# Attention values path: last two heads' values from one stacked hi/lo weight, zero-padded transposed rows, and a direct SBUF-to-SBUF spread into the block-diagonal operand

A Trainium2 kernel in raw Bass, reviewed for correctness before it was run.

## The reference

~~~python
import numpy as np
import jax
import jax.numpy as jnp
def _softmax(x, axis=-1):
    return jax.nn.softmax(x, axis=axis)
def _gelu(x):
    return jax.nn.gelu(x, approximate=True)
def _silu(x):
    return jax.nn.silu(x)
def _sigmoid(x):
    return jax.nn.sigmoid(x)
def _layernorm(x, axis=-1, eps=1e-5):
    m = jnp.mean(x, axis=axis, keepdims=True)
    v = jnp.var(x, axis=axis, keepdims=True)
    return (x - m) / jnp.sqrt(v + eps)
def _scatter_add(tgt, idx, src, axis=0):
    return tgt.at[idx].add(src)
def _segment_sum(src, seg, n):
    return jax.ops.segment_sum(src, seg, n)
kernel_name = 'mk_conv_seq_d1_conv_nchw192_cba063'
def setup_inputs(seed: int = 0):
    np.random.seed(seed)
    _w = jnp.asarray
    def _rec_inputs():
        import jax
        import jax.numpy as jnp
        _gk = jax.random.key(seed)
        x = 7.572e-06 + 1 * jax.random.normal(jax.random.fold_in(_gk, 1), (16, 192, 56, 56), jnp.float32)
        return x
    x = _rec_inputs()
    def _L0_conv_setup():
        import jax, jax.numpy as jnp
        import numpy as np
        DIM = 192
        WIN = 7
        HEADS = 6
        SHIFT = 3
        HID = 4 * DIM
        def _ln(x, w, b, eps=1e-05):
            m = jnp.mean(x, axis=-1, keepdims=True)
            v = jnp.var(x, axis=-1, keepdims=True)
            return (x - m) * jax.lax.rsqrt(v + eps) * w + b
        key = jax.random.key(seed)
        ks = jax.random.split(key, 8)
        B, C, H, W = (16, DIM, 56, 56)
        s = lambda k, shape, fan: jax.random.normal(k, shape, jnp.float32) * (1.0 / np.sqrt(fan))
        return {'x': jax.random.normal(ks[0], (B, C, H, W), jnp.float32), 'norm1_w': jnp.ones((C,), jnp.float32), 'norm1_b': jnp.zeros((C,), jnp.float32), 'qkv_w': s(ks[1], (3 * C, C), C), 'qkv_b': jnp.zeros((3 * C,), jnp.float32), 'proj_w': s(ks[2], (C, C), C), 'proj_b': jnp.zeros((C,), jnp.float32), 'norm2_w': jnp.ones((C,), jnp.float32), 'norm2_b': jnp.zeros((C,), jnp.float32), 'fc1_w': s(ks[3], (HID, C), C), 'fc1_b': jnp.zeros((HID,), jnp.float32), 'fc2_w': s(ks[4], (C, HID), HID), 'fc2_b': jnp.zeros((C,), jnp.float32)}
    _L0_conv_all = _L0_conv_setup()
    _L0_conv_in = {k: v for k, v in _L0_conv_all.items() if k in ('norm1_w', 'norm1_b', 'qkv_w', 'qkv_b', 'proj_w', 'proj_b', 'norm2_w', 'norm2_b', 'fc1_w', 'fc1_b', 'fc2_w', 'fc2_b', )}
    del _L0_conv_all
    return {
        "x": x,
        "L0_conv_norm1_w": _L0_conv_in["norm1_w"],
        "L0_conv_norm1_b": _L0_conv_in["norm1_b"],
        "L0_conv_qkv_w": _L0_conv_in["qkv_w"],
        "L0_conv_qkv_b": _L0_conv_in["qkv_b"],
        "L0_conv_proj_w": _L0_conv_in["proj_w"],
        "L0_conv_proj_b": _L0_conv_in["proj_b"],
        "L0_conv_norm2_w": _L0_conv_in["norm2_w"],
        "L0_conv_norm2_b": _L0_conv_in["norm2_b"],
        "L0_conv_fc1_w": _L0_conv_in["fc1_w"],
        "L0_conv_fc1_b": _L0_conv_in["fc1_b"],
        "L0_conv_fc2_w": _L0_conv_in["fc2_w"],
        "L0_conv_fc2_b": _L0_conv_in["fc2_b"],
    }
def reference(x, L0_conv_norm1_w, L0_conv_norm1_b, L0_conv_qkv_w, L0_conv_qkv_b, L0_conv_proj_w, L0_conv_proj_b, L0_conv_norm2_w, L0_conv_norm2_b, L0_conv_fc1_w, L0_conv_fc1_b, L0_conv_fc2_w, L0_conv_fc2_b):
    import jax
    import jax.numpy as jnp
    def _L0_conv_ref(x, norm1_w, norm1_b, qkv_w, qkv_b, proj_w, proj_b, norm2_w, norm2_b, fc1_w, fc1_b, fc2_w, fc2_b):
        import jax, jax.numpy as jnp
        import numpy as np
        DIM = 192
        WIN = 7
        HEADS = 6
        SHIFT = 3
        HID = 4 * DIM
        def _ln(x, w, b, eps=1e-05):
            m = jnp.mean(x, axis=-1, keepdims=True)
            v = jnp.var(x, axis=-1, keepdims=True)
            return (x - m) * jax.lax.rsqrt(v + eps) * w + b
        B, C, H, W = x.shape
        shift = SHIFT if H > WIN and W > WIN else 0
        shortcut = x
        xl = jnp.transpose(x, (0, 2, 3, 1))
        xl = _ln(xl, norm1_w, norm1_b)
        if shift > 0:
            xl = jnp.roll(xl, shift=(-shift, -shift), axis=(1, 2))
        nH, nW = (H // WIN, W // WIN)
        xw = xl.reshape(B, nH, WIN, nW, WIN, C)
        xw = jnp.transpose(xw, (0, 1, 3, 2, 4, 5)).reshape(-1, WIN * WIN, C)
        Bw, N, _ = xw.shape
        dh = C // HEADS
        qkv = jnp.einsum('bnc,oc->bno', xw, qkv_w) + qkv_b
        qkv = qkv.reshape(Bw, N, 3, HEADS, dh)
        q, k, v = (qkv[:, :, 0], qkv[:, :, 1], qkv[:, :, 2])
        scale = dh ** (-0.5)
        attn = jnp.einsum('bnhd,bmhd->bhnm', q, k) * scale
        attn = jax.nn.softmax(attn, axis=-1)
        out = jnp.einsum('bhnm,bmhd->bnhd', attn, v).reshape(Bw, N, C)
        out = jnp.einsum('bnc,oc->bno', out, proj_w) + proj_b
        xl = out.reshape(B, nH, nW, WIN, WIN, C)
        xl = jnp.transpose(xl, (0, 1, 3, 2, 4, 5)).reshape(B, H, W, C)
        if shift > 0:
            xl = jnp.roll(xl, shift=(shift, shift), axis=(1, 2))
        xl = _ln(xl, norm2_w, norm2_b)
        h = jnp.einsum('bhwc,oc->bhwo', xl, fc1_w) + fc1_b
        h = jax.nn.gelu(h, approximate=False)
        h = jnp.einsum('bhwo,co->bhwc', h, fc2_w) + fc2_b
        return jnp.transpose(h, (0, 3, 1, 2)) + shortcut
    def _gn(v, G=32, eps=1e-5):
        B_, C_, H_, W_ = v.shape
        g = v.reshape(B_, G, C_ // G, H_, W_)
        m = jnp.mean(g, axis=(2, 3, 4), keepdims=True)
        s = jnp.var(g, axis=(2, 3, 4), keepdims=True)
        return ((g - m) / jnp.sqrt(s + eps)).reshape(v.shape)
    def _ln_c(v, eps=1e-6):
        m = jnp.mean(v, axis=1, keepdims=True)
        s = jnp.var(v, axis=1, keepdims=True)
        return (v - m) / jnp.sqrt(s + eps)
    def _ln_t(v, eps=1e-5):
        m = jnp.mean(v, axis=-1, keepdims=True)
        s = jnp.var(v, axis=-1, keepdims=True)
        return (v - m) / jnp.sqrt(s + eps)
    def _to_tokens(v):
        B_, C_, H_, W_ = v.shape
        return v.reshape(B_, C_, H_ * W_).transpose(0, 2, 1)
    def _from_tokens(t, like):
        B_, C_, H_, W_ = like.shape
        return t.transpose(0, 2, 1).reshape(B_, C_, H_, W_)
    x = _L0_conv_ref(x, L0_conv_norm1_w, L0_conv_norm1_b, L0_conv_qkv_w, L0_conv_qkv_b, L0_conv_proj_w, L0_conv_proj_b, L0_conv_norm2_w, L0_conv_norm2_b, L0_conv_fc1_w, L0_conv_fc1_b, L0_conv_fc2_w, L0_conv_fc2_b)
    return x
_drawn_inputs = setup_inputs
def setup_inputs(seed=0):
    import zlib
    import numpy as np
    out = dict(_drawn_inputs(seed))
    spreads = {'L0_conv_norm1_w': (1.0, 0.2),
     'L0_conv_norm1_b': (0.0, 0.1),
     'L0_conv_qkv_b': (0.0, 0.1),
     'L0_conv_proj_b': (0.0, 0.1),
     'L0_conv_norm2_w': (1.0, 0.2),
     'L0_conv_norm2_b': (0.0, 0.1),
     'L0_conv_fc1_b': (0.0, 0.1),
     'L0_conv_fc2_b': (0.0, 0.1)}
    factors = {}
    for name, (base, spread) in spreads.items():
        noise = np.random.default_rng([zlib.crc32(name.encode()), seed]).standard_normal(out[name].shape)
        drawn = base * np.exp(spread * noise) if base else spread * noise
        out[name] = jnp.asarray(drawn.astype(out[name].dtype))
    for name, factor in factors.items():
        out[name] = (out[name] * factor).astype(out[name].dtype)
    return out
~~~

## The kernel before

This version passed the check below.

Parts that the change does not touch are left out, as marked.

~~~python
import itertools
import numpy as np
import concourse.bass as bass
from concourse import mybir
from contextlib import ExitStack
F32 = mybir.dt.float32
F32R = mybir.dt.float32r
ALU = mybir.AluOpType
ACT = mybir.ActivationFunctionType
AX = mybir.AxisListType
B, C, H, W = 16, 192, 56, 56
WIN, SHIFT, HEADS = 7, 3, 6
DH = C // HEADS
HID = 4 * C
N = WIN * WIN
NW = W // WIN
T = NW * N
UPB = H // WIN
UNITS = B * UPB
CM = 128
CR = C - CM
MT = HID // 128
HB = 3
PAIRS = NW // 2
TP = 2 * N
ROW = -(-T // 16) * 16
PAIR_ROW = -(-TP // 16) * 16
WP = 64
KP = WP + N
SLOTS = UPB
AHEAD = SLOTS - 1
XG = 3
SCALE = float(DH) ** -0.5
EPS = 1e-5
PA = 4 * W - SHIFT
PB = T - SHIFT
SMALL = 16 * 6
REST = 16 * (4 + MT)
BANK_USES = [("vt", 0, 5, 0), ("qkv", 4, 7, 0), ("vt", 1, 6, 0), ("fc1", 0, 4, 3), ("fc1", 1, 1, 3),
# ... lines 40 to 44 left out
BANK_OF = {(n, i): b for n, i, b, lag in BANK_USES}
LAGS = 7
# ... lines 47 to 51 left out
        n, i, lag = own[(at - back) % len(own)]
        ago = own[at][2] - (lag + (back - at + len(own) - 1) // len(own))
        if not isinstance(u, int) or 0 <= u + ago < UNITS:
            return n, i, ago
    return None
QKV_COLS = [(2 * C, CM), (2 * C + CM, CR), (0, CM), (C, CM), (CM, CR), (C + CM, CR)]
QKV_TILES = [(0, 128), (128, 64), (192, 128), (320, 128), (448, 128)]
QKV_READS = {4: 6, 3: 8, 2: 10}
QK_COPIES = 10
VMOVES = 16 * 4
def nth(unit, per_unit, i):
    return unit * per_unit + (i + 1)
def swin_block_program(nc, x, n1w, n1b, qkv_wt, qkv_b, proj_wt, proj_b, n2w, n2b,
                       fc1_wt, fc1_b, fc2_wt, fc2_b, out):
    ctx = ExitStack()
    with ctx:
        def sb(name, shape, dt=F32):
            return ctx.enter_context(nc.sbuf_tensor(name, shape, dt))
        def sem(name):
            return ctx.enter_context(nc.semaphore(name))
# ... lines 72 to 81 left out
        qr_rows = sb("qr", [128, PAIRS, PAIR_ROW])
        kr_rows = sb("kr", [128, PAIRS, PAIR_ROW])
        qm, km, qr, kr = (t[:, :, 0:TP] for t in (qm_rows, km_rows, qr_rows, kr_rows))
        half = sb("half", [128, PAIRS])
        eps = sb("eps", [128, PAIRS])
        NQ, NF = 3 * C, HID
        wq = [sb(f"wq_{p}", [128, NQ], F32R) for p in ("mh", "ml", "rh", "rl")]
        wp = [sb(f"wp_{p}", [128, CR + C], F32R) for p in ("mh", "ml", "rh", "rl")]
        w1 = [sb(f"w1_{p}", [128, NF], F32R) for p in ("mh", "ml", "rh", "rl")]
        w2h = sb("w2h", [128, MT, C], F32R)
        w2l = sb("w2l", [128, MT, CM], F32R)
        w2r = sb("w2r", [128, MT, 128], F32R)
        bq = sb("bq", [128, 5])
        pb = sb("pb", [1, CR + C])
        pb_hi = sb("pb_hi", [1, CR + C], F32R)
        b1 = sb("b1", [128, MT])
        b2 = sb("b2", [128, 2])
        raw_q = [sb(f"raw_q_{p}", [128, NQ]) for p in ("m", "r")]
        raw_p = [sb(f"raw_p_{p}", [128, CR + C]) for p in ("m", "r")]
# ... lines 101 to 106 left out
        LP = (96 + T % 128, TP)
# ... lines 108 to 111 left out
        xn = sb("xn", [TP, 2, 2 * C])
        xg = sb("xg", [128, XG, C // 32, 128])
        xtok = sb("xtok", [128, PAIRS, C])
        bc = sb("bc", [128, 2, T, 2])
        ym1 = sb("ym1", [128, T])
        yr1 = sb("yr1", [CR, T])
        spread_out = nc.dram_tensor("mean_rstd", [2, T, 2], F32)
        half_k = sb("half_k", [128, 2])
        bk = sb("bk", [128, 2])
        vbd = sb("vbd", [128, 2, NW, 3, WP])
        vt_m = sb("vt_m", [128, 2, NW, 2, DH])
        vt_r = sb("vt_r", [CR, 2, NW, 2, DH])
        by_token = nc.dram_tensor("values_by_token", [2, C, NW, 2, DH], F32)
        pr = sb("pr", [TP, PAIRS, HEADS * WP])
        mx = sb("mx", [TP, PAIRS, HEADS])
        sm = sb("sm", [TP, PAIRS, HEADS])
        rc = sb("rc", [TP, PAIRS, HEADS])
        pt = sb("pt", [KP, PAIRS, 3, TP])
        yl = sb("yl", [CR, T])
        yr = sb("yr", [CR, T])
        psum = ctx.enter_context(nc.psum_tensor("psum", [128, 8, 512], F32))
        HI_LO = {"x1": [p.rearrange("p (a b d) -> p a b d", a=NW, b=WIN) for p in x1]}
        for name, parts in (("x2", x2), ("o", o)):
            HI_LO[name] = [p[:, :] for p in parts]
        def bank(name, i):
            return psum[:, BANK_OF[name, i], :]
        s_raw = [sem(f"raw_loaded_{i}") for i in range(4)]
# ... lines 139 to 161 left out
        s_stats = [sem(f"bn_stats_done_{i}") for i in range(2)]
        s_mv = [sem(f"mean_var_done_{i}") for i in range(2)]
        s_ve = [sem(f"var_eps_done_{i}") for i in range(2)]
        s_rs = [sem(f"rstd_done_{i}") for i in range(2)]
        s_norm = sem("normalised")
        s_hi = {n: sem(f"hi_{n}") for n in ("x1", "x2", "o")}
        s_lo = {n: sem(f"lo_{n}") for n in ("x1", "x2", "o")}
        s_qkv = sem("qkv_in_sbuf")
        s_vt = sem("values_by_token")
        s_vd = sem("values_in_dram")
        s_vbd = [sem(f"vbd_ready_{i}") for i in range(2)]
        s_mx = sem("row_max")
        s_sub = sem("max_subtracted")
        s_exp = sem("exp_done")
        s_sum = sem("row_sum")
        s_rec = sem("sum_reciprocal")
        s_prob = sem("probabilities")
        s_ptc = sem("pt_in_sbuf")
        s_gelu = sem("gelu_done")
# ... lines 181 to 225 left out
        def evicted(name, i, m):
            ps = (ym1, yr1)[i][:, :] if name == "x1" else bank(name, i)[0:m, 0:T]
            return ps.rearrange("p (r w c) -> p w r c", r=WIN, w=NW) if name == "x1" else ps
        def five(ps, w, c0, m, act):
            wmh, wml, wrh, wrl = w
            xh, xl, xrr = act
# ... lines 232 to 235 left out
            return nc.tensor.matmul(ps, wrl[:, c0:c0 + m], xrr, start=False, stop=True)
        def five_tokens(ps, w, act, c0=0, last=None):
            wmh, wml, wrh, wrl = w
            xh, xl, xrr = act
# ... lines 240 to 243 left out
            return nc.tensor.matmul(ps, xrr if last is None else last, wrl[:, c0:c0 + C], start=False, stop=True)
        def x2_half(s, r0):
            return x2[2][r0:r0 + CR, :].rearrange("p (a b) -> p a b", a=WIN)[:, :, W // 2 * s:W // 2 * (s + 1)]
        def x2_half_psum(s):
# ... lines 248 to 252 left out
        spare_0, spare_1 = list(first_use)[-2:]
        def qkv_columns():
            ends = list(itertools.accumulate(m for _, m in QKV_COLS))
            return [(z - m, c0, m) for z, (c0, m) in zip(ends, QKV_COLS)]
        def norm_vector(eng, vec, cols, loaded):
            eng.dma_start(nwb[:, cols:cols + 1], vec[0:CM].rearrange("(p a) -> p a", a=1)).then_inc(loaded, 16)
            for h in range(2):
                eng.dma_start(nwb[h * CR:(h + 1) * CR, cols + 1:cols + 2],
                              vec[CM:C].rearrange("(p a) -> p a", a=1)).then_inc(loaded, 16)
        def o_rest(t, r0, wi):
            return t[r0:r0 + CR, :].rearrange("p (j i n) -> p i j n", i=2, n=N)[:, wi]
        def o_rest_psum(wi):
            return bank("o", 1)[CR * wi:CR * wi + CR, 0:PAIRS * N].rearrange("p (j n) -> p j n", n=N)
        block = ctx.enter_context(nc.Block())
        @block.sync
        def _(sp):
            def load(b, i):
                if not (isinstance(b, int) and b == 0):
                    sp.wait_ge(s_st[i], b * transfers(i))
                for px, n, at in runs(i):
                    sp.dma_start(xt[:, i, 0, at:at + n], xf[b, 0:CM, px:px + n]).then_inc(s_x[i], 16)
                    sp.dma_start(xt[0:CR, i, 1, at:at + n], xf[b, CM:C, px:px + n]).then_inc(s_x[i], 16)
            def load_groups(u):
                s_ = u % XG
# ... lines 277 to 294 left out
            def store(b, i):
                sp.wait_ge(s_ym, b * UPB + (i + 1))
                sp.wait_ge(s_or, b * UPB + (i + 1))
                for px, n, at in runs(i):
                    sp.dma_start(of[b, 0:CM, px:px + n], xt[:, i, 0, at:at + n]).then_inc(s_st[i], 16)
                    sp.dma_start(of[b, CM:C, px:px + n], xt[0:CR, i, 1, at:at + n]).then_inc(s_st[i], 16)
            load_groups(0)
            for at, c0, m in qkv_columns():
                sp.dma_start(raw_q[0][:, at:at + m], qkv_wt[0:CM, c0:c0 + m]).then_inc(s_raw[0], 16)
            load(0, 0)
            load_groups(1)
# ... lines 306 to 310 left out
                sp.dma_start(raw_p[0][:, d0:d0 + m], proj_wt[0:CM, c0:c0 + m]).then_inc(s_raw[1], 16)
                for h in range(2):
                    sp.dma_start(raw_p[1][h * CR:(h + 1) * CR, d0:d0 + m], proj_wt[CM:C, c0:c0 + m]).then_inc(s_raw[1], 16)
            for m in range(MT):
                sp.dma_start(b1[:, m:m + 1], fc1_b[m * 128:(m + 1) * 128].rearrange("(p a) -> p a", a=1)).then_inc(s_rest, 16)
            sp.dma_start(pb[:, 0:CR], proj_b[CM:C].rearrange("(a c) -> a c", a=1)).then_inc(s_rest, 16)
            sp.dma_start(pb[:, CR:CR + C], proj_b.rearrange("(a c) -> a c", a=1)).then_inc(s_rest, 16)
            sp.dma_start(b2[:, 0:1], fc2_b[0:CM].rearrange("(p a) -> p a", a=1)).then_inc(s_rest, 16)
            sp.dma_start(b2[0:CR, 1:2], fc2_b[CM:C].rearrange("(p a) -> p a", a=1)).then_inc(s_rest, 16)
            def values_to_dram(u):
                sp.wait_ge(s_vt, nth(u, 2, 1))
                if u > 1:
                    sp.wait_ge(s_vbd[u % 2], 16 * 4 * (u // 2))
                sp.dma_start(by_token[u % 2, 0:CM], vt_m[:, u % 2]).then_inc(s_vd, 16)
                sp.dma_start(by_token[u % 2, CM:C], vt_r[:, u % 2]).then_inc(s_vd, 16)
            def spread(u):
                sp.wait_ge(s_vd, 16 * 2 * (u + 1))
                if u > 1:
                    sp.wait_ge(s_pe["o"], nth(u - 2, 1, 0))
                of_pair = by_token[u % 2].rearrange("(p e t) w b d -> e b t w p d", p=3, e=2)
                for e in range(2):
                    dst = vbd[:, u % 2, :, :, DH * e:DH * e + DH]
                    sp.dma_start(dst[WP * e:WP * e + DH], of_pair[e, 0]).then_inc(s_vbd[u % 2], 16)
                    sp.dma_start(dst[WP * e + DH:WP * e + N], of_pair[e, 1, 2 * DH - N:DH]).then_inc(s_vbd[u % 2], 16)
            for t in range(UNITS + 7):
                if t < UNITS:
                    if t > 2:
                        load_groups(t)
                    if 1 < t < AHEAD:
                        load(0, t)
                if 0 <= t - 2 < UNITS:
                    if t - 2 > 0:
                        stats_in(t - 2)
                if 0 <= t - 4 < UNITS:
                    spread(t - 4)
                if 0 <= t - 1 < UNITS:
                    if t - 1 > 0:
                        stats_out(t - 1)
                if 0 <= t - 3 < UNITS:
                    values_to_dram(t - 3)
                if 0 <= t - 7 < UNITS:
                    store((t - 7) // UPB, (t - 7) % UPB)
                    if t - 7 + AHEAD < UNITS:
                        load((t - 7 + AHEAD) // UPB, (t - 7 + AHEAD) % UPB)
            for i in range(SLOTS):
                sp.wait_ge(s_st[i], B * transfers(i))
        def steps(step):
            for t in range(UNITS + LAGS):
                step(t, t % SLOTS, t // SLOTS)
# ... lines 360 to 362 left out
        def _(pe):
            pe.wait_ge(s_id, 2)
            def claim(u, parts, *data):
                latest = {id(done): (done, 0, per, n) for done, per, n in data}
                for name, i in parts:
                    if u == 0 and (name, i) == first_use[spare_0]:
                        pe.wait_ge(s_bias, 2)
                    if u == 0 and (name, i) == first_use[spare_1]:
                        pe.wait_ge(s_bias, 3)
                    use = use_before(name, i, u)
                    if use is not None:
                        done, back, per, n = last_read(*use)
                        latest[id(done)] = max(latest.get(id(done), (done, -UNITS, per, n)), (done, back, per, n), key=lambda x: x[1:])
                for done, back, per, n in latest.values():
                    pe.wait_ge(done, nth(u + back, per, n))
            pe.wait_ge(s_small, SMALL)
            pe.wait_ge(s_raw[0], 16 * 18)
            for t, (c0, m) in enumerate(QKV_TILES):
                ps = psum[0:m, spare_0, t:t + 1]
                nc.tensor.matmul(ps, raw_q[0][:, c0:c0 + m], nwb[:, 2:3], start=True, stop=False)
                last = nc.tensor.matmul(ps, raw_q[1][0:CR, c0:c0 + m], nwb[0:CR, 3:4], start=False, stop=True)
            last.then_inc(s_bias_mm, 1)
            pe.wait_ge(s_zero, 1)
            pe.wait_ge(s_zero_qk, 5)
            pe.wait_ge(s_split, 1)
            def hidden_bias_products():
                pe.wait_ge(s_n2, SMALL)
                pe.wait_ge(s_raw[2], 16 * 3)
                for m in range(MT):
                    ps = psum[:, spare_1, m:m + 1]
                    nc.tensor.matmul(ps, raw_1[0][:, m * 128:(m + 1) * 128], nwb[:, 6:7], start=True, stop=False)
                    last = nc.tensor.matmul(ps, raw_1[1][0:CR, m * 128:(m + 1) * 128], nwb[0:CR, 7:8], start=False, stop=True)
                last.then_inc(s_bias_mm, 1)
            def project(u, j):
                if u == 0 and j == 0:
                    pe.wait_ge(s_split, 4)
                if j % 2 == 0:
                    claim(u, [("ln2", j // 2)], (s_lo["o"], 3, 2))
# ... lines 401 to 403 left out
                if j % 2 == 1:
                    last.then_inc(s_pe["ln2"], 1)
            def x2_channels(u, g):
                claim(u, [("x2", g)])
# ... lines 408 to 411 left out
                else:
                    for c in range(2):
                        place = bank("x2", 1)[:, 0:T // 2].rearrange("p (a b d) -> p b a d", a=WIN, b=NW // 2)[:, 2 * c:2 * c + 2]
                        last = nc.tensor.transpose(place, xn[:, c, CM:2 * CM], ident[0:TP, 0:TP])
                last.then_inc(s_pe["x2"], 1)
            def fc1(u, m):
                claim(u, [("fc1", m)], (s_lo["x2"], 3, 2))
                five(bank("fc1", m)[:, 0:T], w1, m * 128, 128, [p[:, :] for p in x2]).then_inc(s_pe["fc1"], 1)
            def fc2_hi(u, m):
                claim(u, [("fc2", 0), ("fc2", 1)] if m == 0 else [], (s_hh, MT, m))
# ... lines 422 to 426 left out
            def fc2_lo(u, m):
                if m < MT - 1:
                    pe.wait_ge(s_hl, nth(u, MT - 1, m))
                else:
                    pe.wait_ge(s_hl_last, nth(u, 1, 0))
                z, b = m == MT - 1, m % HB
                ym, yx = bank("fc2", 0)[:, 0:T], bank("fc2", 1)[:, 0:T]
                nc.tensor.matmul(ym, w2h[:, m, 0:CM], hl[:, b, :], start=False, stop=z)
                nc.tensor.matmul(yx[0:CR], w2h[:, m, CM:C], hl[:, b, :], start=False, stop=z,
                                 skip_group_check=True).then_inc(s_pe["fc2"], 1)
            def scores(u, j):
                claim(u, [("s", j)], (s_qkv, QK_COPIES, QK_COPIES - 1))
                ps = bank("s", j)[0:TP, :]
                for wi in range(2):
                    w = 2 * j + wi
                    nc.tensor.matmul(ps[:, TP * wi:TP * wi + TP], qm[:, w, :], km[:, w, :], start=True, stop=True)
                nc.tensor.matmul(ps[:, 2 * TP:3 * TP], qr[:, j, :], kr[:, j, :], start=True, stop=True).then_inc(s_pe["s"], 1)
            def probs_t(u, j):
                claim(u, [("pt", j)], (s_prob, PAIRS, j))
                for p in range(3):
                    last = nc.tensor.transpose(bank("pt", j)[:, TP * p:TP * p + TP],
                                               pr[:, j, 2 * WP * p:2 * WP * p + 2 * WP], ident[0:TP, 0:TP])
                last.then_inc(s_pe["pt"], 1)
            def weighted(u, j):
                if j == 0:
                    pe.wait_ge(s_vbd[u % 2], nth(u // 2, VMOVES, VMOVES - 1))
                    claim(u, [("o", 0), ("o", 1)], (s_ptc, PAIRS, 0))
                else:
                    claim(u, [], (s_ptc, PAIRS, j))
                for wi, p in ((0, 0), (0, 1), (1, 0), (1, 1), (0, 2), (1, 2)):
                    if p < 2:
                        w = 2 * j + wi
                        ps = bank("o", 0)[WP * p:WP * p + WP, N * w:N * w + N]
                    else:
                        ps = bank("o", 1)[WP * wi:WP * wi + WP, N * j:N * j + N]
                    block, side = (wi, p) if p < 2 else (2, wi)
                    last = nc.tensor.matmul(ps, vbd[0:KP, u % 2, 2 * j + wi, p, :], pt[:, j, block, N * side:N * side + N],
                                            start=True, stop=True)
                if j == PAIRS - 1:
                    last.then_inc(s_pe["o"], 1)
            def qkv(u, tile):
                c0, m = QKV_TILES[tile]
                claim(u, [("qkv", tile)], (s_lo["x1"], 2, 1))
                five(bank("qkv", tile)[0:m, 0:T], wq, c0, m, [p[:, :] for p in x1]).then_inc(s_pe["qkv"], 1)
                if u == 0 and tile == 4:
                    hidden_bias_products()
            def values_main(u):
                claim(u, [("vt", 1)])
                five(bank("vt", 1)[:, 0:T], wq, 0, CM, [p[:, :] for p in x1]).then_inc(s_pe["vt"], 1)
            def values_rest(u):
                claim(u, [("vt", 0)], (s_lo["x1"], 2, 1))
                five(bank("vt", 0)[0:CR, 0:T], wq, CM, CR, [p[:, :] for p in x1]).then_inc(s_pe["vt"], 1)
            def step(t, k, it):
                u = units(t)
                if u[0] is not None:
                    values_rest(u[0])
                if u[4] is not None:
                    fc2_lo(u[4], 3)
                if u[0] is not None:
                    qkv(u[0], 4)
                if u[4] is not None:
# ... lines 488 to 547 left out
        def _(act):
# ... lines 549 to 553 left out
            for at, c0, m in qkv_columns():
                t, r = next((k, at - a) for k, (a, n) in enumerate(QKV_TILES) if a <= at < a + n)
                act.dma_start(bq[r:r + m, t:t + 1], qkv_b[c0:c0 + m].rearrange("(p a) -> p a", a=1)).then_inc(s_bq, 16)
            act.dma_start(raw_1[0][:, :], fc1_wt[0:CM, :]).then_inc(s_raw[2], 16)
            for h in range(2):
                act.dma_start(raw_1[1][h * CR:(h + 1) * CR, :], fc1_wt[CM:C, :]).then_inc(s_raw[2], 16)
            act.dma_start(raw_2[:, :, :], fc2_wt.rearrange("(m p) n -> p m n", p=128)).then_inc(s_raw[3], 16)
            for vec, cols in ((n2w, 4), (n2b, 6)):
                norm_vector(act, vec, cols, s_n2)
            def copy(dst, src, done):
                nc.scalar.activation(dst, src, ACT.Copy).then_inc(done, 1)
            def biased(dst, src, bias, done):
                return nc.scalar.activation(dst, src, ACT.Identity, bias=bias).then_inc(done, 1)
            def hi_part(name, u, g):
                dst, m = ((0, CM), (2, CR))[g]
                if name == "x1":
                    act.wait_ge((s_ym1, s_yr1)[g], nth(u, 1, 0))
                    if u > 0:
                        act.wait_ge(s_pe["qkv"], nth(u - 1, 3, 2))
                        act.wait_ge(s_pe["vt"], nth(u - 1, 2, 1))
                elif g == 0 or name != "o":
                    act.wait_ge(s_pe[name], nth(u, 1 if name == "o" else 2, g))
                if name == "x2" and g == 1:
                    for s in range(2):
# ... lines 578 to 582 left out
                            biased(o_rest(t, 0, wi), o_rest_psum(wi), bq[CR * wi:CR * wi + CR, 1:2], s_hi["o"])
                    return
                src = evicted(name, g, m)
                if name == "o":
                    biased(HI_LO[name][dst][0:m], src, bq[0:m, g:g + 1], s_hi[name])
                else:
                    copy(HI_LO[name][dst][0:m], src, s_hi[name])
                if name == "x1" and g == 1 and u == 0:
                    act.wait_ge(s_zero, 1)
                    act.wait_ge(s_zero_qk, 5)
                    act.wait_ge(s_bias, 2)
            def gelu_hi(u, m):
                if u == 0 and m == 0:
                    act.wait_ge(s_bias, 3)
                if m >= HB:
                    act.wait_ge(s_pe["fc2"], nth(u, MT, m - HB))
                act.wait_ge(s_pe["fc1"], nth(u, MT, m))
                nc.scalar.activation(hh[:, m % HB, :], bank("fc1", m)[:, 0:T], ACT.Gelu, bias=b1[:, m:m + 1]).then_inc(s_hh, 1)
            def gelu_full(u, m):
                nc.scalar.activation(hf[:, m % HB, :], bank("fc1", m)[:, 0:T], ACT.Gelu, bias=b1[:, m:m + 1]).then_inc(s_gelu, 1)
            def y_low(u):
                act.wait_ge(s_pe["fc2"], nth(u, MT, MT - 1))
                copy(yl[:, :], bank("fc2", 1)[CR:128, 0:T], s_ylo)
            def exps(u, j):
                act.wait_ge(s_sub, nth(u, PAIRS, j))
                nc.scalar.activation(probs(j), probs(j), ACT.Exp, scale=SCALE).then_inc(s_exp, 1)
            def pt_copy(u, j):
                act.wait_ge(s_pe["pt"], nth(u, PAIRS, j))
                copy(pt[:, j, :, :], bank("pt", j)[0:KP, 0:3 * TP].rearrange("p (a m) -> p a m", a=3), s_ptc)
            q_side = qm.rearrange("p w (s n) -> p w s n", s=2)
# ... lines 613 to 617 left out
            def q_out(u, s):
                if s == 0:
                    act.wait_ge(s_pe["qkv"], nth(u, 3, 2))
                r = 2 * DH * s
                biased(q_side[r:r + 2 * DH, :, s, :], qk_source(2)[r:r + 2 * DH], bq[r:r + 2 * DH, 2:3], s_qkv)
            def k_out(u, s):
                if s == 0:
                    act.wait_ge(s_pe["qkv"], nth(u, 3, 1))
                nc.scalar.activation(k_side[:, :, s, :], qk_source(3), ACT.Identity, bias=bk[:, s:s + 1],
                                     scale=half_k[:, s:s + 1]).then_inc(s_qkv, 1)
            def q_rest_out(u):
                act.wait_ge(s_pe["qkv"], nth(u, 3, 0))
                by_pair = qk_source(4).rearrange("p (j w) n -> p w j n", w=2)
                for w in range(2):
# ... lines 632 to 704 left out
        def _(dve):
# ... lines 706 to 711 left out
            def split(n, w, raw, cols, nw, scaled):
                sm_, sr_ = raw
                dve.wait_ge(s_raw[n], 16 * (18, 6, 3)[n])
                if nw is not None:
                    if n:
                        dve.wait_ge(s_split, n)
                    nc.vector.tensor_scalar(scl_m[:, 0:cols], sm_[:, 0:cols], nwb[:, nw:nw + 1], None, ALU.mult).then_inc(s_scaled, 1)
                    nc.vector.tensor_scalar(scl_r[:, 0:cols], sr_[:, 0:cols], nwb[:, nw + 1:nw + 2], None, ALU.mult).then_inc(s_scaled, 1)
                    scaled += 2
                    dve.wait_ge(s_scaled, scaled)
                    sm_, sr_ = scl_m, scl_r
                nc.vector.tensor_copy(w[0][:, :], sm_[:, 0:cols]).then_inc(s_scaled, 1)
                nc.vector.tensor_copy(w[2][:, :], sr_[:, 0:cols]).then_inc(s_scaled, 1)
                scaled += 2
                dve.wait_ge(s_scaled, scaled)
                nc.vector.tensor_tensor(w[1][:, :], sm_[:, 0:cols], w[0][:, :].bitcast(F32), ALU.subtract)
                low = CR if n == 1 else 128
                nc.vector.tensor_tensor(w[3][0:low, :], sr_[0:low, 0:cols], w[2][0:low, :].bitcast(F32), ALU.subtract).then_inc(s_split, 1)
                return scaled
            def first_weights():
                dve.wait_ge(s_small, SMALL)
                dve.wait_ge(s_zero, 1)
                for h in range(4):
                    nc.vector.memset(half_k[DH * h:DH * h + DH, h % 2:h % 2 + 1], 1.0)
                scaled = split(0, wq, raw_q, NQ, 0, 0)
                dve.wait_ge(s_bq, 16 * 6)
                dve.wait_ge(s_bias_mm, 1)
                for t, (c0, m) in enumerate(QKV_TILES):
                    last = nc.vector.tensor_tensor(bq[0:m, t:t + 1], bq[0:m, t:t + 1], psum[0:m, spare_0, t:t + 1], ALU.add)
                last.then_inc(s_bias, 1)
                dve.wait_ge(s_bias, 1)
                nc.vector.tensor_copy(bq[CR:128, 1:2], bq[0:CR, 1:2])
                nc.vector.tensor_scalar(bk[:, :], half_k[:, :], bq[:, 3:4], None, ALU.mult).then_inc(s_bias, 1)
                return scaled
            def other_weights(scaled):
# ... lines 747 to 760 left out
                nc.vector.tensor_tensor(w2l[:, :, :], raw_2[:, :, 0:CM], w2h[:, :, 0:CM].bitcast(F32), ALU.subtract)
                nc.vector.tensor_tensor(w2r[:, :, CR:128], raw_2[:, :, CM:C], w2r[:, :, 0:CR].bitcast(F32), ALU.subtract).then_inc(s_split, 1)
                dve.wait_ge(s_bias_mm, 2)
                nc.vector.tensor_tensor(b1[:, :], b1[:, :], psum[:, spare_1, 0:MT], ALU.add).then_inc(s_bias, 1)
            def token_blocks(u):
                dve.wait_ge(s_xg[u % XG], 16 * sum(len(group_runs(v % UPB)) for v in range(u % XG, u + 1, XG)))
# ... lines 767 to 807 left out
            def lo_part(name, u, g):
# ... lines 809 to 817 left out
                if name == "o":
                    nc.vector.scalar_tensor_tensor(out=lo, in0=src, scalar=bq[0:m, g:g + 1], in1=hi.bitcast(F32),
                                                   op0=ALU.add, op1=ALU.subtract).then_inc(s_lo[name], 1)
                else:
                    nc.vector.tensor_tensor(lo, src, hi.bitcast(F32), ALU.subtract).then_inc(s_lo[name], 1)
            def hidden_lo(u, m):
                dve.wait_ge(s_gelu, nth(u, MT, m))
                b = m % HB
                nc.vector.tensor_tensor(hl[:, b, :], hf[:, b, :], hh[:, b, :].bitcast(F32), ALU.subtract).then_inc(s_hl, 1)
            def finish_main(u, k):
                dve.wait_ge(s_pe["fc2"], nth(u, MT, MT - 1))
                nc.vector.scalar_tensor_tensor(out=xt[:, k, 0, :], in0=bank("fc2", 0)[:, 0:T], scalar=b2[:, 0:1],
                                               in1=xt[:, k, 0, :], op0=ALU.add, op1=ALU.add).then_inc(s_ym, 1)
            def finish_rest(u):
                dve.wait_ge(s_ylo, nth(u, 1, 0))
                if not (isinstance(u, int) and u == 0):
                    dve.wait_ge(s_or, u)
                nc.vector.scalar_tensor_tensor(out=yr[:, :], in0=bank("fc2", 1)[0:CR, 0:T], scalar=b2[0:CR, 1:2],
                                               in1=yl[:, :], op0=ALU.add, op1=ALU.add).then_inc(s_yr, 1)
            def score_rows(j):
                return bank("s", j)[0:TP, 0:HEADS * N].rearrange("p (h m) -> p h m", m=N)
            def row_max(u, j):
                dve.wait_ge(s_pe["s"], nth(u, PAIRS, j))
                nc.vector.reduce_max(mx[:, j, :], score_rows(j), AX.X).then_inc(s_mx, 1)
            def less_max(u, j):
                dve.wait_ge(s_mx, nth(u, PAIRS, j))
                most = mx[:, j, :].unsqueeze(2).to_broadcast([TP, HEADS, N])
                nc.vector.tensor_tensor(probs(j), score_rows(j), most, ALU.subtract).then_inc(s_sub, 1)
            def row_sum(u, j):
                dve.wait_ge(s_exp, nth(u, PAIRS, j))
                nc.vector.reduce_sum(sm[:, j, :], probs(j), AX.X).then_inc(s_sum, 1)
            def row_scale(u, j):
                dve.wait_ge(s_sum, nth(u, PAIRS, j))
                nc.vector.reciprocal(rc[:, j, :], sm[:, j, :]).then_inc(s_rec, 1)
            def v_out(u, c):
                if u > 1:
                    dve.wait_ge(s_vd, 16 * 2 * (u - 1))
                dve.wait_ge(s_pe["vt"], nth(u, 2, c))
                blocks = bass.AP(psum, BANK_OF["vt", c] * 512, [[8 * 512, (CR, CM)[c]], [N, NW], [N - DH, 2], [1, DH]])
                nc.vector.transpose((vt_r, vt_m)[c][:, u % 2], blocks).then_inc(s_vt, 1)
            def step(t, k, it):
                u = units(t)
                if u[4] is not None:
                    less_max(u[4], 2)
                    row_sum(u[4], 0)
                if u[1] is not None:
                    if u[1] > 1:
                        mean_var(0, u[1], 0)
                if u[4] is not None:
# ... lines 867 to 988 left out
        def _(pool):
            nc.gpsimd.memset(ident[:, :], 0.0).then_inc(s_id, 1)
            nc.gpsimd.memset(half[:, :], -0.5).then_inc(s_ve[0], 1)
            nc.gpsimd.memset(eps[:, :], EPS).then_inc(s_ve[0], 1)
            pool.wait_ge(s_id, 1)
            nc.gpsimd.affine_select(out=ident[:, :], in_=ident[:, :], compare_op=ALU.not_equal, fill=1.0,
                                    base=0, pattern=[[-1, 128]], channel_multiplier=1).then_inc(s_id, 1)
            for t in (qm_rows, km_rows, qr_rows, kr_rows, vbd):
                nc.gpsimd.memset(t[:], 0.0).then_inc(s_zero_qk, 1)
            pool.wait_ge(s_ve[0], 2)
            def rstd(ln, u):
                pool.wait_ge(s_mv[ln], nth(u, PAIRS, PAIRS - 1))
                nc.gpsimd.tensor_tensor(ve[ln][:, :], mv[ln][:, :, 1], eps[0:LP[ln], :], ALU.add).then_inc(s_ve[ln], 1)
                pool.wait_ge(s_ve[ln], nth(u, 1, 0) + (2 if ln == 0 else 0))
                to = rs[:, :] if ln else mv[0][:, :, 1]
                nc.gpsimd.tensor_tensor(to, ve[ln][:, :], half[0:LP[ln], 0:PAIRS], ALU.pow).then_inc(s_rs[ln], 1)
            def less_mean_rest(u, k):
                pool.wait_ge(s_mr[u % 2], 16 * (u // 2 + 1))
                pool.wait_ge(s_x[k], (u // SLOTS + 1) * transfers(k))
                if u > 0:
                    pool.wait_ge(s_lo["x1"], nth(u - 1, 2, 1))
                nc.gpsimd.tensor_tensor(yr1[:, :], xt[0:CR, k, 1, :], bc[0:CR, u % 2, :, 0], ALU.subtract).then_inc(s_yr1_sub, 1)
            def times_rstd_rest(u):
                pool.wait_ge(s_yr1_sub, nth(u, 1, 0))
                nc.gpsimd.tensor_tensor(yr1[:, :], yr1[:, :], bc[0:CR, u % 2, :, 1], ALU.mult).then_inc(s_yr1, 1)
            def hidden_lo_last(u):
                pool.wait_ge(s_gelu, nth(u, MT, MT - 1))
                b = (MT - 1) % HB
                nc.gpsimd.tensor_tensor(hl[:, b, :], hf[:, b, :], hh[:, b, :].bitcast(F32), ALU.subtract).then_inc(s_hl_last, 1)
            def scaled_probs(u, j):
                pool.wait_ge(s_rec, nth(u, PAIRS, j))
                each = rc[:, j, :].unsqueeze(2).to_broadcast([TP, HEADS, N])
                nc.gpsimd.tensor_tensor(probs(j), probs(j), each, ALU.mult).then_inc(s_prob, 1)
            def residual(u, k):
                pool.wait_ge(s_yr, nth(u, 1, 0))
                nc.gpsimd.tensor_tensor(xt[0:CR, k, 1, :], yr[:, :], xt[0:CR, k, 1, :], ALU.add).then_inc(s_or, 1)
            def step(t, k, it):
                u = units(t)
                if u[4] is not None:
# ... lines 1028 to 1031 left out
                    scaled_probs(u[3], 0)
                if u[0] is not None:
                    if u[0] > 0:
                        rstd(0, u[0])
                if u[1] is not None:
                    if u[1] > 0:
                        less_mean_rest(u[1], (k - 1) % SLOTS)
                    if u[1] > 0:
                        times_rstd_rest(u[1])
                if u[4] is not None:
                    rstd(1, u[4])
                if u[3] is not None:
                    scaled_probs(u[3], 1)
                if u[6] is not None:
                    residual(u[6], (k - 6) % SLOTS)
                if u[3] is not None:
                    scaled_probs(u[3], 2)
            rstd(0, 0)
            less_mean_rest(0, 0)
            times_rstd_rest(0)
            steps(step)
def kernel(x, L0_conv_norm1_w, L0_conv_norm1_b, L0_conv_qkv_w, L0_conv_qkv_b, L0_conv_proj_w, L0_conv_proj_b,
           L0_conv_norm2_w, L0_conv_norm2_b, L0_conv_fc1_w, L0_conv_fc1_b, L0_conv_fc2_w, L0_conv_fc2_b):
    import concourse.bacc as bacc
    from concourse.bass_utils import run_bass_kernel_spmd
    given = {
        "x": x, "norm1_w": L0_conv_norm1_w, "norm1_b": L0_conv_norm1_b,
        "qkv_wt": np.asarray(L0_conv_qkv_w).T, "qkv_b": L0_conv_qkv_b,
# ... lines 1060 to 1066 left out
    for name, a in given.items():
        a = np.ascontiguousarray(a)
        arrays[f"in_{name}"] = a
        args.append(nc.dram_tensor(f"in_{name}", a.shape, mybir.dt.from_np(a.dtype), kind="ExternalInput").ap())
    args.append(nc.dram_tensor("out", (B, C, H, W), F32, kind="ExternalOutput").ap())
# ... lines 1072 to 1074 left out
~~~

## The change

The values no longer go through a DRAM scratch tensor on their way to the block-diagonal operand `vbd`. The vector engine transposes them into rows that already hold the zero gaps, so one 512-element run per token fills a whole `vbd` row, with twelve SBUF-to-SBUF transfers per unit. For the last two heads, the high and low parts of the weight stand side by side as 128 columns (`wv_m`, `wv_r`). Three matmuls then replace five; the low half is moved down 64 partitions and added on the Pool engine.

~~~diff
--- before.py
+++ after.py
@@ -57,9 +57,10 @@
 QKV_COLS = [(2 * C, CM), (2 * C + CM, CR), (0, CM), (C, CM), (CM, CR), (C + CM, CR)]
 QKV_TILES = [(0, 128), (128, 64), (192, 128), (320, 128), (448, 128)]
 QKV_READS = {4: 6, 3: 8, 2: 10}
 QK_COPIES = 10
-VMOVES = 16 * 4
+VMOVES = 16 * 12
+VROW = DH + NW * WP
 def nth(unit, per_unit, i):
     return unit * per_unit + (i + 1)
 def swin_block_program(nc, x, n1w, n1b, qkv_wt, qkv_b, proj_wt, proj_b, n2w, n2b,
                        fc1_wt, fc1_b, fc2_wt, fc2_b, out):
@@ -87,8 +88,10 @@
         NQ, NF = 3 * C, HID
         wq = [sb(f"wq_{p}", [128, NQ], F32R) for p in ("mh", "ml", "rh", "rl")]
         wp = [sb(f"wp_{p}", [128, CR + C], F32R) for p in ("mh", "ml", "rh", "rl")]
         w1 = [sb(f"w1_{p}", [128, NF], F32R) for p in ("mh", "ml", "rh", "rl")]
+        wv_m = sb("wv_m", [128, 128], F32R)
+        wv_r = sb("wv_r", [128, 128], F32R)
         w2h = sb("w2h", [128, MT, C], F32R)
         w2l = sb("w2l", [128, MT, CM], F32R)
         w2r = sb("w2r", [128, MT, 128], F32R)
         bq = sb("bq", [128, 5])
@@ -117,12 +120,12 @@
         yr1 = sb("yr1", [CR, T])
         spread_out = nc.dram_tensor("mean_rstd", [2, T, 2], F32)
         half_k = sb("half_k", [128, 2])
         bk = sb("bk", [128, 2])
-        vbd = sb("vbd", [128, 2, NW, 3, WP])
-        vt_m = sb("vt_m", [128, 2, NW, 2, DH])
-        vt_r = sb("vt_r", [CR, 2, NW, 2, DH])
-        by_token = nc.dram_tensor("values_by_token", [2, C, NW, 2, DH], F32)
+        vbd = sb("vbd", [128, 2, 3, NW, WP])
+        vt_m = sb("vt_m", [128, 2, 2, VROW])
+        vt_r = sb("vt_r", [128, 2, 2, VROW])
+        vt_l = sb("vt_l", [CR, 2, VROW])
         pr = sb("pr", [TP, PAIRS, HEADS * WP])
         mx = sb("mx", [TP, PAIRS, HEADS])
         sm = sb("sm", [TP, PAIRS, HEADS])
         rc = sb("rc", [TP, PAIRS, HEADS])
@@ -167,9 +170,10 @@
         s_hi = {n: sem(f"hi_{n}") for n in ("x1", "x2", "o")}
         s_lo = {n: sem(f"lo_{n}") for n in ("x1", "x2", "o")}
         s_qkv = sem("qkv_in_sbuf")
         s_vt = sem("values_by_token")
-        s_vd = sem("values_in_dram")
+        s_vlow = sem("low_part_of_last_values_moved")
+        s_vsum = sem("last_values_summed")
         s_vbd = [sem(f"vbd_ready_{i}") for i in range(2)]
         s_mx = sem("row_max")
         s_sub = sem("max_subtracted")
         s_exp = sem("exp_done")
@@ -258,8 +262,10 @@
             eng.dma_start(nwb[:, cols:cols + 1], vec[0:CM].rearrange("(p a) -> p a", a=1)).then_inc(loaded, 16)
             for h in range(2):
                 eng.dma_start(nwb[h * CR:(h + 1) * CR, cols + 1:cols + 2],
                               vec[CM:C].rearrange("(p a) -> p a", a=1)).then_inc(loaded, 16)
+        def of_blocks(rows):
+            return rows[:, :, DH:].rearrange("p b (w c) -> p w b c", w=NW)[:, :, :, 0:DH]
         def o_rest(t, r0, wi):
             return t[r0:r0 + CR, :].rearrange("p (j i n) -> p i j n", i=2, n=N)[:, wi]
         def o_rest_psum(wi):
             return bank("o", 1)[CR * wi:CR * wi + CR, 0:PAIRS * N].rearrange("p (j n) -> p j n", n=N)
@@ -316,23 +322,25 @@
             sp.dma_start(pb[:, 0:CR], proj_b[CM:C].rearrange("(a c) -> a c", a=1)).then_inc(s_rest, 16)
             sp.dma_start(pb[:, CR:CR + C], proj_b.rearrange("(a c) -> a c", a=1)).then_inc(s_rest, 16)
             sp.dma_start(b2[:, 0:1], fc2_b[0:CM].rearrange("(p a) -> p a", a=1)).then_inc(s_rest, 16)
             sp.dma_start(b2[0:CR, 1:2], fc2_b[CM:C].rearrange("(p a) -> p a", a=1)).then_inc(s_rest, 16)
-            def values_to_dram(u):
+            def low_part(u):
+                sp.wait_ge(s_vt, nth(u, 2, 0))
+                if u > 0:
+                    sp.wait_ge(s_vsum, nth(u - 1, 1, 0))
+                sp.dma_start(vt_l[:, :, DH:], vt_r[CR:128, u % 2, :, DH:]).then_inc(s_vlow, 16)
+            def spread(u):
                 sp.wait_ge(s_vt, nth(u, 2, 1))
                 if u > 1:
-                    sp.wait_ge(s_vbd[u % 2], 16 * 4 * (u // 2))
-                sp.dma_start(by_token[u % 2, 0:CM], vt_m[:, u % 2]).then_inc(s_vd, 16)
-                sp.dma_start(by_token[u % 2, CM:C], vt_r[:, u % 2]).then_inc(s_vd, 16)
-            def spread(u):
-                sp.wait_ge(s_vd, 16 * 2 * (u + 1))
-                if u > 1:
                     sp.wait_ge(s_pe["o"], nth(u - 2, 1, 0))
-                of_pair = by_token[u % 2].rearrange("(p e t) w b d -> e b t w p d", p=3, e=2)
-                for e in range(2):
-                    dst = vbd[:, u % 2, :, :, DH * e:DH * e + DH]
-                    sp.dma_start(dst[WP * e:WP * e + DH], of_pair[e, 0]).then_inc(s_vbd[u % 2], 16)
-                    sp.dma_start(dst[WP * e + DH:WP * e + N], of_pair[e, 1, 2 * DH - N:DH]).then_inc(s_vbd[u % 2], 16)
+                for head in range(HEADS):
+                    p, e = head // 2, head % 2
+                    rows, r = (vt_m, DH * head) if head < 4 else (vt_r, DH * (head - 4))
+                    at = DH * (1 - e)
+                    if head == 4:
+                        sp.wait_ge(s_vsum, nth(u, 1, 0))
+                    for b, r0, to, n in ((0, 0, 0, DH), (1, 2 * DH - N, DH, N - DH)):
+                        sp.dma_start(vbd[WP * e + to:WP * e + to + n, u % 2, p], rows[r + r0:r + r0 + n, u % 2, b, at:at + NW * WP]).then_inc(s_vbd[u % 2], 16)
             for t in range(UNITS + 7):
                 if t < UNITS:
                     if t > 2:
                         load_groups(t)
@@ -342,13 +350,13 @@
                     if t - 2 > 0:
                         stats_in(t - 2)
                 if 0 <= t - 4 < UNITS:
                     spread(t - 4)
+                if 0 <= t - 3 < UNITS:
+                    low_part(t - 3)
                 if 0 <= t - 1 < UNITS:
                     if t - 1 > 0:
                         stats_out(t - 1)
-                if 0 <= t - 3 < UNITS:
-                    values_to_dram(t - 3)
                 if 0 <= t - 7 < UNITS:
                     store((t - 7) // UPB, (t - 7) % UPB)
                     if t - 7 + AHEAD < UNITS:
                         load((t - 7 + AHEAD) // UPB, (t - 7 + AHEAD) % UPB)
@@ -382,9 +390,9 @@
                 nc.tensor.matmul(ps, raw_q[0][:, c0:c0 + m], nwb[:, 2:3], start=True, stop=False)
                 last = nc.tensor.matmul(ps, raw_q[1][0:CR, c0:c0 + m], nwb[0:CR, 3:4], start=False, stop=True)
             last.then_inc(s_bias_mm, 1)
             pe.wait_ge(s_zero, 1)
-            pe.wait_ge(s_zero_qk, 5)
+            pe.wait_ge(s_zero_qk, 7)
             pe.wait_ge(s_split, 1)
             def hidden_bias_products():
                 pe.wait_ge(s_n2, SMALL)
                 pe.wait_ge(s_raw[2], 16 * 3)
@@ -459,9 +467,9 @@
                         ps = bank("o", 0)[WP * p:WP * p + WP, N * w:N * w + N]
                     else:
                         ps = bank("o", 1)[WP * wi:WP * wi + WP, N * j:N * j + N]
                     block, side = (wi, p) if p < 2 else (2, wi)
-                    last = nc.tensor.matmul(ps, vbd[0:KP, u % 2, 2 * j + wi, p, :], pt[:, j, block, N * side:N * side + N],
+                    last = nc.tensor.matmul(ps, vbd[0:KP, u % 2, p, 2 * j + wi, :], pt[:, j, block, N * side:N * side + N],
                                             start=True, stop=True)
                 if j == PAIRS - 1:
                     last.then_inc(s_pe["o"], 1)
             def qkv(u, tile):
@@ -473,10 +481,14 @@
             def values_main(u):
                 claim(u, [("vt", 1)])
                 five(bank("vt", 1)[:, 0:T], wq, 0, CM, [p[:, :] for p in x1]).then_inc(s_pe["vt"], 1)
             def values_rest(u):
-                claim(u, [("vt", 0)], (s_lo["x1"], 2, 1))
-                five(bank("vt", 0)[0:CR, 0:T], wq, CM, CR, [p[:, :] for p in x1]).then_inc(s_pe["vt"], 1)
+                claim(u, [("vt", 0)], (s_lo["x1"], 2, 0))
+                ps = bank("vt", 0)[:, 0:T]
+                nc.tensor.matmul(ps, wv_m[:, :], x1[0][:, :], start=True, stop=False)
+                nc.tensor.matmul(ps, wv_m[:, :], x1[1][:, :], start=False, stop=False)
+                pe.wait_ge(s_lo["x1"], nth(u, 2, 1))
+                nc.tensor.matmul(ps, wv_r[:, :], x1[2][:, :], start=False, stop=True).then_inc(s_pe["vt"], 1)
             def step(t, k, it):
                 u = units(t)
                 if u[0] is not None:
                     values_rest(u[0])
@@ -588,9 +600,9 @@
                 else:
                     copy(HI_LO[name][dst][0:m], src, s_hi[name])
                 if name == "x1" and g == 1 and u == 0:
                     act.wait_ge(s_zero, 1)
-                    act.wait_ge(s_zero_qk, 5)
+                    act.wait_ge(s_zero_qk, 7)
                     act.wait_ge(s_bias, 2)
             def gelu_hi(u, m):
                 if u == 0 and m == 0:
                     act.wait_ge(s_bias, 3)
@@ -724,8 +736,12 @@
                 nc.vector.tensor_copy(w[2][:, :], sr_[:, 0:cols]).then_inc(s_scaled, 1)
                 scaled += 2
                 dve.wait_ge(s_scaled, scaled)
                 nc.vector.tensor_tensor(w[1][:, :], sm_[:, 0:cols], w[0][:, :].bitcast(F32), ALU.subtract)
+                if n == 0:
+                    for pair, raw_, of in ((wv_m, sm_, w[0]), (wv_r, sr_, w[2])):
+                        nc.vector.tensor_copy(pair[:, 0:CR], of[:, CM:C].bitcast(F32))
+                        nc.vector.tensor_tensor(pair[:, CR:128], raw_[:, CM:C], of[:, CM:C].bitcast(F32), ALU.subtract)
                 low = CR if n == 1 else 128
                 nc.vector.tensor_tensor(w[3][0:low, :], sr_[0:low, 0:cols], w[2][0:low, :].bitcast(F32), ALU.subtract).then_inc(s_split, 1)
                 return scaled
             def first_weights():
@@ -850,12 +866,12 @@
                 dve.wait_ge(s_sum, nth(u, PAIRS, j))
                 nc.vector.reciprocal(rc[:, j, :], sm[:, j, :]).then_inc(s_rec, 1)
             def v_out(u, c):
                 if u > 1:
-                    dve.wait_ge(s_vd, 16 * 2 * (u - 1))
+                    dve.wait_ge(s_vbd[u % 2], nth(u // 2 - 1, VMOVES, VMOVES - 1))
                 dve.wait_ge(s_pe["vt"], nth(u, 2, c))
-                blocks = bass.AP(psum, BANK_OF["vt", c] * 512, [[8 * 512, (CR, CM)[c]], [N, NW], [N - DH, 2], [1, DH]])
-                nc.vector.transpose((vt_r, vt_m)[c][:, u % 2], blocks).then_inc(s_vt, 1)
+                blocks = bass.AP(psum, BANK_OF["vt", c] * 512, [[8 * 512, 128], [N, NW], [N - DH, 2], [1, DH]])
+                nc.vector.transpose(of_blocks((vt_r, vt_m)[c][:, u % 2]), blocks).then_inc(s_vt, 1)
             def step(t, k, it):
                 u = units(t)
                 if u[4] is not None:
                     less_max(u[4], 2)
@@ -1014,8 +1030,11 @@
             def hidden_lo_last(u):
                 pool.wait_ge(s_gelu, nth(u, MT, MT - 1))
                 b = (MT - 1) % HB
                 nc.gpsimd.tensor_tensor(hl[:, b, :], hf[:, b, :], hh[:, b, :].bitcast(F32), ALU.subtract).then_inc(s_hl_last, 1)
+            def last_values(u):
+                pool.wait_ge(s_vlow, 16 * (u + 1))
+                nc.gpsimd.tensor_tensor(of_blocks(vt_r[0:CR, u % 2]), of_blocks(vt_r[0:CR, u % 2]), of_blocks(vt_l), ALU.add).then_inc(s_vsum, 1)
             def scaled_probs(u, j):
                 pool.wait_ge(s_rec, nth(u, PAIRS, j))
                 each = rc[:, j, :].unsqueeze(2).to_broadcast([TP, HEADS, N])
                 nc.gpsimd.tensor_tensor(probs(j), probs(j), each, ALU.mult).then_inc(s_prob, 1)
@@ -1037,8 +1056,10 @@
                     if u[1] > 0:
                         less_mean_rest(u[1], (k - 1) % SLOTS)
                     if u[1] > 0:
                         times_rstd_rest(u[1])
+                if u[2] is not None:
+                    last_values(u[2])
                 if u[4] is not None:
                     rstd(1, u[4])
                 if u[3] is not None:
                     scaled_probs(u[3], 1)
@@ -1046,8 +1067,10 @@
                     residual(u[6], (k - 6) % SLOTS)
                 if u[3] is not None:
                     scaled_probs(u[3], 2)
             rstd(0, 0)
+            for t in (vt_m, vt_r):
+                nc.gpsimd.memset(t[:], 0.0).then_inc(s_zero_qk, 1)
             less_mean_rest(0, 0)
             times_rstd_rest(0)
             steps(step)
 def kernel(x, L0_conv_norm1_w, L0_conv_norm1_b, L0_conv_qkv_w, L0_conv_qkv_b, L0_conv_proj_w, L0_conv_proj_b,
~~~

## The check

The check is the build for the chip, then a run in the instruction-level simulator with its race detector on. The run must end, and the outputs must be finite and agree with the reference within bounds. The ways it can end:

A. it passes
B. a data race: two accesses to the same memory (SBUF, PSUM or DRAM) that nothing orders, a PSUM bank conflict among them
C. a semaphore race: a wait that different increments can meet, or an increment or clear that is not ordered with a wait and can change what the wait sees
D. deadlock or hang: instructions wait on each other for ever, whether the build finds the cycle, the simulator stops, or the run times out
E. NaN or inf turns up in an output or on the way
F. wrong values: finite, but they differ from the reference by more than the check allows
G. a read of memory that was never written or still holds another tile's data, or an access out of bounds
H. the build refuses the kernel: no space, an operand or instruction that the hardware rules do not allow, or a check of the builder such as low-precision accumulation
I. the chip stops the program with an error

## The review, before the run

**Order of waits (deadlock).** Pool now blocks in `last_values(u)` at its step u+2. That needs `low_part(u)`, issued at SP step u+3 after `stats_in(u+1)` and `spread(u-1)`.
- `spread(u-1)` needs `s_vsum` of u-1 (Pool step u+1) and `s_pe["o"]` of u-3. Both come earlier.
- `less_mean_rest(u+1)`, ahead of `last_values(u)` on Pool, needs `stats_in(u+1)`, which SP issues before `low_part(u)`.
- `low_part(u)` needs `v_out(u, 0)`. That must come on DVE before anything waiting on `rstd(1, u-2)`, which Pool runs after `last_values(u)`. `values_rest` opens the PE step, while LN2 of u-2 follows that unit's weighted sum and projection, so the order should hold. The DVE step list is not shown in full.
- The two new memsets sit after `rstd(0, 0)`. The PE bias products that `first_weights` waits for come before `pe.wait_ge(s_zero_qk, 7)`, and `rstd(0, 0)` needs only `mean_var(0, 0, j)`, which DVE issues before `first_weights`, so there is no startup cycle.

**vt_m, vt_r (two halves by parity).** `v_out(u)` waits for `nth(u // 2 - 1, VMOVES, VMOVES - 1)` = 192·(u//2), which is every spread transfer through u-2. Heads 4 and 5 of that spread waited on `s_vsum`, which followed `s_vlow`. The low-part read and the Pool add are therefore closed too.

**vt_l (one buffer).** `low_part(u)` waits for `s_vsum` ≥ u, so the previous add has finished. Only one transfer on `s_vlow` is in flight.

**vbd.** `spread` waits for `s_pe["o"]` of u-2. The initial zeros are ordered by the chain Pool → PE (`s_zero_qk` 7) → DVE → SP. `spread(u)` follows both `v_out(u)` calls, so increments of two units never mix on `s_vbd`. Twelve transfers × 16 = 192 matches `VMOVES`.

**Layout.** Data sits at columns 32+64w to 64+64w of a 544-wide row; all else is zero.
- e=0 starts at 32 and gives [data, zero] per window, ending at 544.
- e=1 starts at 0 and gives [zero, data], ending at 512.
- Block 1 starts at token 17, so rows 15 to 31 are tokens 32 to 48. They land at `to`=32, n=17.
- Rows 49 to 63 of `vbd` keep the memset zeros.
- `weighted` uses the new index order.
- `vt_l` columns 0 to 31 are never written and never read.

The Trainium skill's page "VectorE: DVE Perf Modes" describes the vector transpose as independent 32×32 blocks. Rows 64 to 127 of `vt_r` thus hold the low parts of heads 4 and 5 in the same order as rows 0 to 63.

**Weights and matmuls.** `of[:, CM:C]` is columns 128 to 191, the last values in `QKV_COLS` order. `raw_` is the scaled copy, because `sm_` was rebound earlier. The pair writes precede the `s_split` increment on the same engine, and PE waits for it. The three products summed over both halves include the old five plus low×low, so precision does not drop.

The first two products wait for only the first `s_lo["x1"]` increment. That is sound if `lo_part` runs g=0 then g=1 on DVE, as its indexing suggests. `x1[2]` has its own wait.

**PSUM.** Output now covers 128 rows of bank 5, and `claim` guards whole banks. No other group is opened between the three matmuls.

**Space.** Growth is about 14.6 KB per partition. A tally of visible tensors plus guesses for the hidden ones is near 202 KB. The Trainium skill's page "SBUF — State Buffer" gives about 208 KiB usable, so it should fit.

**Operand shapes.** The spread destination is [n, 8, 64] and its source [n, 512]. Element counts agree and the destination is contiguous, but a strict shape check would refuse it. The Pool add and the transpose output use three free dims; existing `x1` operands and the transpose input already do.

**Least trusted.** The unequal DMA shapes in `spread`, then the position of `v_out(u, 0)` in the hidden DVE order.

A 74%, B 4%, C 1%, D 7%, E 1%, F 2%, G 1%, H 9%, I 1%

Forecast: A.

## The result

The version passed the check. It also gave the right result on a Trainium2 chip.

## Which parts matter

Each of these was run through the same check:

- the change without its part at lines 386 to 478 (from `pe.wait_ge(s_zero_qk, 5)`) of the kernel before: was refused by the build ("IndexError: index 3 for dimension 2 is out of range [0, 3) for [128, 2, 3, 8, 64]. Note bass does not support negative indexing. /   line 554, in _: steps(step) /   line 367, in steps: step(t, t % SLOTS, t // SLOTS)")

## Why

The pass, and the right result on a chip, say that the whole holds. The explanation below is read from the code; one run with a part left out bears on a single point of it.

**Index order of `vbd`.** The tensor is now `[128, 2, 3, NW, WP]`, and the PE reads `vbd[0:KP, u % 2, p, 2 * j + wi, :]`. With the PE part left out, the old order stayed, and the build refused: "index 3 for dimension 2 is out of range [0, 3) for [128, 2, 3, 8, 64]". That is `2 * j + wi` reaching 3 at j=1, wi=1. The same part also held the wait on `s_zero_qk` and the new `values_rest`. The build stopped before anything ran, so that run says nothing about either.

**The chain for the last two heads.** DVE writes `vt_r` and raises `s_vt`. SP's `low_part(u)` waits for 2u+1 and raises `s_vlow`. Pool waits for `16 * (u + 1)`, adds, and raises `s_vsum`. SP's `spread(u)` waits for that at `if head == 4`.
- On the SP queue `low_part(u)` is issued in trip u+3 and `spread(u)` in trip u+4, so the holder stands ahead of the waiter.
- Had `spread(u)` stood ahead of `low_part(u)`, SP would have stopped at `s_vsum`. Pool raises that only after the transfer queued behind it. Not run.
- The count 2u+1 needs `v_out(u, 0)` before `v_out(u, 1)` on DVE. The PE raises `s_pe["vt"]` in that order; the DVE calls themselves are left out above.

**Reuse of `vt_m` and `vt_r`.** `nth(u // 2 - 1, VMOVES, VMOVES - 1)` is 192·(u // 2). Six heads by two transfers by 16 is 192, so every spread of that parity through u-2 has landed. Its transfers for heads 4 and 5 followed `s_vsum`, which followed `s_vlow`, so the low-part read and the add are covered too. A `VMOVES` left at `16 * 4` would let both this wait and the one in `weighted` pass before all twelve transfers have landed. Not run.

**`vt_l` and `vbd`.** `low_part(u)` waits for `s_vsum` ≥ u, so the single `vt_l` is free. `spread(u)` waits for `s_pe["o"]` of u-2 before writing its half of `vbd`.

**Zero gaps.** Data stands at columns 32+64w to 64+64w of a 544-wide row. A 512-long run from column 32 gives data then zero in each window; from column 0 it gives zero then data. `at = DH * (1 - e)` picks the start. The swapped choice would put both heads of a pair in the wrong columns. Not run. The vector transpose writes only the data columns, so the first memset serves every unit.

**Rows.** The second token block starts at 17, so rows 15 to 31 hold tokens 32 to 48 and go to row 32 onward of the head's 64-row group. Rows 49 to 63 keep the zeros.

**Weights.** Both pairs read `of` after the wait on `s_scaled`, and their low parts subtract it from the scaled `sm_` and `sr_`. They stand before the instruction that raises `s_split`, which the PE waits for.

**Not settled.** It is not shown whether the raised waits of 7 are needed: Pool issues the two memsets before `less_mean_rest(0, 0)`, so the wait for `yr1` may order them already. The lines that set the hidden DVE order, `claim`'s `last_read` and the full SBUF tally are left out; only the pass speaks for them.

## On a chip

A simulator pass does not by itself show that real DMA and engine timing keeps the SP, Pool and DVE chain through `vt_r` and `vt_l` in order, but this version also gave the right result on a Trainium2 chip. That is the reported chip result; how many runs or which timings it covered is not shown.

## The review in hindsight

The forecast of A was right. The deciding step was following `vt_r` through all four users and closing it with one wait: 192·(u//2) on `s_vbd` covers the spread, and the spread of heads 4 and 5 already stands behind `s_vsum` and `s_vlow`. Placing `low_part(u)` at SP step u+3 behind `spread(u-1)`, and checking that what `spread(u-1)` needs comes earlier, answered the suspicion of a deadlock between SP and Pool.

The two places named as least trusted both held. The build took the spread's `[n, 8, 64]` destination with a `[n, 512]` source. The hidden place of `v_out(u, 0)` caused neither a hang nor a race in the check.

The review noted that `weighted` "uses the new index order" in one short line. The run with that part left out shows this edit was essential: the old order was refused at index 3. The review took the chain through the wait of 7 as the ordering of the zeros, and the code supports that. The Pool program order before `less_mean_rest(0, 0)` may order the two new memsets too, which no run here settles.

## What to carry to other kernels

When a tensor's dimensions are reordered, follow every reader with its largest index. Here the build caught the stale reader only because an index that runs to 7 met a dimension of size 3; dimensions of equal size would give no such bound to trip over.
When the number of transfers on a shared semaphore changes, recount every wait against the full total. The Trainium skill's page "DMA: Bandwidth & Descriptors" says that a DMA's data has all landed only at its full increment of 16, and that increments of two DMAs in flight on one semaphore can fill each other's count.
